# A change to a kernel

A Trainium2 kernel in raw Bass. Each change is traced through the code before it is run; then its result is given, and at the end why.

## The inputs

From the reference program:

~~~python
kernel_name = 'mk_early_fusion_embed_d1_tok_img768_r4_804004'
~~~

The reference program's inputs, by name, type and shape:

~~~text
x: float32 [64, 3, 64, 64]
x_txt: int32 [64, 77]
mask_BS_i1_0: int32 [64, 77]
pos_BS: int32 [64, 77]
mask_BS_i0_1: int32 [64, 77]
itok_BS_0_3: int32 [64, 77]
itok_BS_0_9: int32 [64, 77]
L0_tok_W: float32 [192, 768]
L0_tok_b: float32 [192]
L0_txt_W_word: float32 [30522, 192]
L0_txt_W_type: float32 [2, 192]
L0_txt_W_pos: float32 [128, 192]
L0_txt_W_match_ent: float32 [2, 192]
L0_txt_W_sf_ent: float32 [4, 192]
L0_txt_W_match_tok: float32 [2, 192]
L0_txt_W_sf_tok: float32 [4, 192]
L0_txt_W_etype: float32 [10, 192]
L0_txt_W_atype_ent: float32 [2, 192]
L0_txt_W_amatch: float32 [4, 192]
L0_txt_ln_gamma: float32 [192]
L0_txt_ln_beta: float32 [192]
L0_attn_w_qkv: float32 [192, 768]
L0_attn_temp: float32 [12, 1]
L0_attn_w_out: float32 [768, 192]
L0_attn_b_out: float32 [192]
L0_ffn_P: float32 [8, 192, 16]
L0_ffn_C: float32 [8, 64, 16]
L0_ffn_W1: float32 [8, 64, 16, 32]
L0_ffn_b1: float32 [8, 64, 32]
L0_ffn_W2: float32 [8, 64, 32, 16]
L0_ffn_b2: float32 [8, 64, 16]
L0_ffn_G1: float32 [128, 64]
L0_ffn_g1b: float32 [64]
L0_ffn_G2: float32 [64, 192]
L0_ffn_g2b: float32 [192]
~~~

## The kernel

This version passes the check below. Parts that the changes do not touch are left out, as marked.

~~~python
from contextlib import ExitStack
import numpy as np
import concourse.bass as bass
from concourse import mybir
from concourse.alu_op_type import AluOpType as ALU
ACT = mybir.ActivationFunctionType
AX = mybir.AxisListType
F32 = mybir.dt.float32
BF16 = mybir.dt.bfloat16
I32 = mybir.dt.int32
B = 64
NI, NT = 16, 77
N = NI + NT
TOK = B * N
D = 192
D1 = D - 128
KIN = 768
KC = KIN // 128
JJ = 11
TT = 112
SMALL = 26
HEADS, DH = 12, 64
INNER = HEADS * DH
CH = INNER // 128
UB = 4
UT = UB * N
ST = 124
SUB = UT // ST
UNITS = B // UB
S, R, M, H, G = 8, 16, 64, 32, 64
E = S * M
TN = 496
TILES = TOK // TN
TSUB = TN // ST
EB, KH = M // 16, H // 8
PAIRS = S // 2
BLOCKS = 2 * EB
QUADS = BLOCKS * PAIRS
ZP = [0, 0, 0, 1, 1, 2]
WP = [0, 1, 2, 0, 1, 0]
ZROWS = 6 * R + 3
SENTINEL = -3.0e38
LATE = 28200
ARENA = 38840
# ... lines 45 to 70 stand in the diff
    with ExitStack() as ctx:
        def sem(name):
            return ctx.enter_context(nc.semaphore(name))
        def sb(name, shape, dt=F32):
            return ctx.enter_context(nc.sbuf_tensor(name, shape, dt))
        h0 = nc.dram_tensor("h0_scratch", (TOK, D), F32, kind="Internal").ap()
        h1d = nc.dram_tensor("h1_scratch", (TOK, D), F32, kind="Internal").ap()
        zq = nc.dram_tensor("z_parts", (3, S * R, TOK), BF16, kind="Internal").ap()
        bq = nc.dram_tensor("bias_codes", (S * R, TOK), F32, kind="Internal").ap()
        gq = nc.dram_tensor("gates", (E, TOK), F32, kind="Internal").ap()
        ident = sb("ident", [128, 128])
        w1s = sb("w1_stack", [ZROWS, E * H], BF16)
        w2p = sb("w2_pad", [128, S * 16, 32])
        b2p = sb("b2_pad", [128, PAIRS, 32])
        g1w = sb("g1w", [128, G])
        g1b = sb("g1b", [G, 1])
        g2w = sb("g2w", [G + 1, D])
        arena = sb("arena", [128, ARENA])
        class Carver:
            def __init__(self, start=0, end=ARENA):
                self.at, self.end = start, end
            def __call__(self, rows, shape, dt=F32):
                words = int(np.prod(shape)) * (2 if dt == BF16 else 4)
                words = -(-words // 4)
                ap = arena[0:rows, self.at:self.at + words]
                self.at += words
                assert self.at <= self.end, self.at
                if dt != F32:
                    ap = ap.bitcast(dt)
                if len(shape) > 1:
                    names = "abcd"[:len(shape)]
# ... lines 102 to 112 stand in the diff
        w1f = cr(128, [2048])
        w1r = cr(128, [2048])
        b1r = cr(32, [512])
        w2f = cr(128, [EB, S, KH * R])
        wtok = c1(128, [KC, D])
        tokb = c1(1, [D])
        ones_row = c1(1, [128])
        wpos = c1(128, [D])
        wsmall = c1(SMALL, [D])
        rowidx = c1(SMALL, [1])
        iota_i = c1(128, [1], I32)
        iota_f = c1(128, [1])
        widx = c1(TT, [JJ * 4], I32)
        wnow = c1(TT, [2, 4], I32)
        pos_ids = c1(128, [B * NT], I32)
        small_ids = c1(SMALL, [B * NT], I32)
        word = c1(TT, [2, 4, D])
        ohp = c1(128, [2, 4, TT])
        ohs = c1(SMALL, [2, 4, TT])
        emb = c1(TT, [2, 4 * D])
        tst = c1(TT, [4, 6])
        tmv = c1(TT, [4, 2])
        tve = c1(TT, [4])
        trs = c1(TT, [4])
        tneg = c1(TT, [4])
        mhalf = c1(TT, [4])
        tnorm = c1(TT, [2, 4, D])
        tgam = c1(TT, [D])
# ... lines 141 to 144 left out
        b1f = c1(32, [EB, 128])
# ... lines 146 to 161 left out
        attended_end = c2.at
# ... lines 163 to 182 left out
        prc = c2(128, [1])
        pi = c2(128, [N + 1])
        pss = c2(128, [1])
        pse = c2(128, [1])
        rsc = c2(128, [CH, UB])
        dots = c2(128, [CH, UB])
        dsc = c2(128, [CH, UB])
        dmi = c2(128, [CH, UB])
        natt = c2(128, [CH, UB])
        h1 = c2(ST, [SUB, D])
        zf = c2(128, [UT])
        zr = c2(128, [UT])
        zh = c2(128, [3, UT], BF16)
        sc = c2(ST, [SUB, S, M + 8])
        v8 = c2(ST, [SUB, S, 8])
        v4 = c2(ST, [SUB, S, 8])
        mr = c2(ST, [SUB, S, M + 8])
        sd = c2(ST, [SUB, E])
        se = c2(ST, [SUB, E])
        gu = c2(ST, [SUB, E])
        gs = c2(ST, [SUB, S])
        gr = c2(ST, [SUB, S])
        gg = c2(ST, [SUB, E])
        ct = Carver(LATE, LATE + 3 * 1024 + 3 * 256)
        gh = ct(128, [4, UT])
        bt = ct(128, [UT])
        c3 = Carver()
        gst = c3(128, [2, PAIRS, TN])
# ... lines 211 to 217 stand in the diff
        y1 = c3(G + 1, [TN])
        bias_t = c3(128, [TN])
        h1t = c3(ST, [TSUB, D])
        outt = c3(ST, [2, TSUB, D])
        s_w = sem("weights_loaded")
        s_w1f, s_w2f, s_b2f = sem("w1_raw_loaded"), sem("w2_raw_loaded"), sem("b2_raw_loaded")
        s_const = sem("pool_constants")
        s_cstd = sem("dve_constants")
        s_zero = sem("constants_zeroed")
        s_wc, s_ws = sem("w1_cast_to_part"), sem("w1_rest_taken")
        s_bc = sem("b2_placed")
        s_w2c = sem("w2_placed")
        s_stack = sem("w1_stack_written")
        s_xt = sem("patches_loaded")
        s_tl = sem("text_tables_loaded")
        s_ix = sem("word_ids_loaded")
        s_tneg, s_xm = sem("means_negated"), sem("mean_taken_off")
        s_word = [sem("words_gathered0"), sem("words_gathered1")]
        s_oh, s_tps, s_emb, s_tst = sem("onehots_made"), sem("table_rows_summed"), sem("emb_summed"), sem("text_stats")
        s_tmv, s_tve, s_trs, s_tn = sem("text_moments"), sem("text_var_eps"), sem("text_rstd"), sem("text_normed")
        s_tmul, s_to = sem("text_scaled"), sem("text_ready")
        s_todma = [sem("text_stored0"), sem("text_stored1")]
        s_ips, s_iev = sem("image_summed"), sem("image_copied")
        s_idma = [sem("image_stored0"), sem("image_stored1")]
        s_w2l = sem("attention_weights_loaded")
        s_c2 = sem("attention_constants")
        s_c2d = sem("attention_constants_dve")
        s_x0, s_xr, s_xb = sem("x0_loaded"), sem("residual_loaded"), sem("residual_biased")
# ... lines 246 to 254 left out
        s_nm, s_inv, s_L = sem("norms_floored"), sem("norms_inverted"), sem("head_weights")
        s_lg, s_lt, s_lm, s_pe = sem("logits"), sem("logits_tempered"), sem("logits_max"), sem("logits_exp")
        s_pr, s_pi, s_ps, s_pse, s_pix = (sem("pi_recip"), sem("pi_made"), sem("pi_sum"), sem("pi_sum_eps"),
                                          sem("pi_complete"))
        s_pb = sem("pi_spread")
        s_wpi, s_rsc = sem("w_pi"), sem("pi_scale_copied")
        s_w2pi = sem("w2_pi")
        s_dt, s_ds, s_dm, s_na = sem("dots_summed"), sem("dots_scaled"), sem("dots_negated"), sem("neg_attn")
        s_o, s_hp, s_h1, s_h1d = sem("attended"), sem("out_product"), sem("h1_ready"), sem("h1_stored")
        s_z, s_zf, s_z1, s_zr, s_z2, s_z3, s_zd = (sem("z_product"), sem("z_copied"), sem("z_part1"), sem("z_rest"),
                                                   sem("z_part2"), sem("z_part3"), sem("z_stored"))
        s_sp, s_sc, s_v8, s_v4, s_mr = (sem("scores"), sem("scores_copied"), sem("top8"), sem("top4"),
                                        sem("chosen_marked"))
        s_sd, s_se, s_gu, s_gs, s_gr, s_gg = (sem("scores_shifted"), sem("scores_exp"), sem("gates_raw"),
                                              sem("gates_summed"), sem("gates_recip"), sem("gates_ready"))
        s_gt, s_gc, s_gd = sem("gates_transposed"), sem("gates_copied"), sem("gates_stored")
        s_gl = [sem(f"gates_loaded{q}") for q in range(2)]
        s_zl = [sem(f"codes_loaded{q}") for q in range(2)]
        s_ones = sem("one_rows_set")
        s_hp1, s_hid = sem("hidden_product"), sem("hidden_gelu")
        s_gat, s_pg = sem("hidden_gated"), sem("hidden_gated_by_pool")
        s_code, s_comb = sem("chunk_decoded"), sem("code_copied")
        s_f1, s_y1, s_f2, s_out = sem("g1_product"), sem("g1_gelu"), sem("g2_product"), sem("out_added")
        s_h1l, s_od = sem("h1_loaded"), [sem("out_stored0"), sem("out_stored1")]
        def wait_apart(eng, *waits):
            held = [(sm, v if isinstance(v, int) else eng.to_reg(v)) for sm, v in waits]
            if any(not isinstance(v, int) for _, v in held):
# ... lines 282 to 288 stand in the diff
            return (s * KH + k) * EB + hb
        h0_b = h0.rearrange("(b n) d -> b n d", b=B)
        h0_u = h0.rearrange("(u s p) d -> u p s d", s=SUB, p=ST)
        h1_u = h1d.rearrange("(u s p) d -> u p s d", s=SUB, p=ST)
        h1_t = h1d.rearrange("(u s p) d -> u p s d", s=TSUB, p=ST)
        out_t = t["out"].rearrange("b n d -> (b n) d").rearrange("(u s p) d -> u p s d", s=TSUB, p=ST)
        gq_w = gq.rearrange("(q e) t -> e q t", e=128)
        gq_r = gq.rearrange("(j o m) t -> o m j t", j=PAIRS, o=2)
        zq_r = zq.rearrange("p (j o r) t -> p o r j t", j=PAIRS, o=2)
        def units_first(ap, e):
            return ap.rearrange("p (e k m h) -> p e k h m", e=EB, k=KH, m=16)[:, e]
        def stacked(ap, e):
            return ap.rearrange("p (k h e m) -> p e k h m", e=EB, k=KH, m=16)[:, e]
        s_wnow = sem("word_indices_placed")
        s_bp, s_bt, s_bd, s_bl = (sem("bias_product"), sem("bias_copied"), sem("bias_stored"),
                                  sem("bias_loaded"))
        s_cb = sem("bias_added")
        def stage1_over(eng):
            eng.wait_ge(s_todma[0], 64 * 6)
            eng.wait_ge(s_todma[1], 64 * 5)
            eng.wait_ge(s_idma[0], 16 * 4)
            eng.wait_ge(s_idma[1], 16 * 4)
            eng.wait_ge(s_ws, 2)
            eng.wait_ge(s_bc, 1)
            eng.wait_ge(s_w2c, 1)
        def has(u):
            return not isinstance(u, int) or 0 <= u < UNITS
# ... lines 316 to 321 left out
        block = ctx.enter_context(nc.Block())
        @block.sync
        def _(sp):
# ... lines 325 to 327 left out
            sp.dma_start(pos_ids, t["pos_ids"][0:1, :].to_broadcast([128, B * NT])).then_inc(s_tl, 16)
            sp.dma_start(wpos, t["w_pos"]).then_inc(s_tl, 16)
            sp.dma_start(wsmall, t["w_small"]).then_inc(s_tl, 16)
            sp.dma_start(tgam, t["gamma"][0:1, :].to_broadcast([TT, D])).then_inc(s_tl, 16)
            sp.dma_start(tbet, t["beta"][0:1, :].to_broadcast([TT, D])).then_inc(s_tl, 16)
# ... lines 333 to 335 left out
            for s in range(S):
                sp.dma_start(b1f[KH * s:KH * s + KH],
                             t["b1"][16 * s:16 * s + 16].rearrange("(e k) x -> k e x", e=EB)).then_inc(s_w1f, 16)
            sp.dma_start(b2f, t["b2"]).then_inc(s_b2f, 16)
            sp.dma_start(g1w[:], t["g1"]).then_inc(s_w, 16)
            sp.dma_start(g1b[:], t["g1b"]).then_inc(s_w, 16)
            sp.dma_start(g2w[0:G], t["g2"]).then_inc(s_w, 16)
            sp.dma_start(g2w[G:G + 1], t["g2b"]).then_inc(s_w, 16)
# ... lines 344 to 346 left out
            sp.dma_start(bout, t["b_out"][0:1, :].to_broadcast([ST, D])).then_inc(s_w2l, 16)
# ... lines 348 to 363 left out
            w2_from = t["w2"].rearrange("(m g a) (s e x) -> a e g m s x", m=16, a=2, s=S, e=EB)
            for a in range(2):
                for e in range(EB):
                    for g in range(EB):
# ... lines 368 to 406 left out
            for i in range(6):
                sp.dma_start(w1s[R * i:R * i + R].rearrange("r (s x) -> r s x", s=S),
                             w1h[:, WP[i]]).then_inc(s_stack, 16)
            for p in range(3):
                sp.dma_start(w1s[6 * R + p:6 * R + p + 1], b1h[:, p]).then_inc(s_stack, 16)
# ... lines 412 to 417 left out
            def load_codes(tile, half):
                for i in range(6):
                    sp.dma_start(zst[R * i:R * i + R, half],
                                 zq_r[ZP[i], half, :, :, bass.ds(tile * TN, TN)]).then_inc(s_zl[half], 16)
            def load_gates(tile, o):
                for h in range(2):
                    sp.dma_start(gst[64 * h:64 * h + 64, o],
                                 gq_r[o, :, :, bass.ds(tile * TN, TN)]).then_inc(s_gl[o], 16)
# ... lines 426 to 435 left out
            def load_bias(tile):
                wait_apart(sp, (s_cb, tile))
                sp.dma_start(bias_t, bq[:, bass.ds(tile * TN, TN)]).then_inc(s_bl, 16)
            def load_h1(tile):
                wait_apart(sp, (s_out, TSUB // 2 * tile))
                sp.dma_start(h1t, h1_t[tile]).then_inc(s_h1l, 16)
            def store_out(tile, par):
                wait_apart(sp, (s_out, TSUB // 2 * (tile + 1)))
# ... lines 444 to 448 left out
            def refill(tile, o):
                wait_apart(sp, (s_hp1, DUOS * (tile - 1) + DUOS // 2 * (o + 1)))
                load_codes(tile, o)
                last = DUOS // 2 * (o + 1) - 1
                wait_apart(sp, (s_gat, dve_gated(tile - 1, last)), (s_pg, pool_gated(tile - 1, last)))
# ... lines 454 to 456 left out
            with sp.Fori(0, (TILES - 2) // 2) as i:
# ... lines 458 to 464 left out
            load_bias(TILES - 1)
            store_out(TILES - 2, 0)
            load_h1(TILES - 1)
            store_out(TILES - 1, 1)
            for par in range(2):
                wait_apart(sp, (s_od[par], 16 * (TILES // 2 + 1)))
        @block.gpsimd
        def _(pool):
# ... lines 473 to 532 left out
            def shift(u, s):
                pool.wait_ge(s_v8, SUB * u + s + 1)
                wait(pool, s_se, SUB * u)
                p_.tensor_tensor(sd[:, s].rearrange("p (a b) -> p a b", a=S), sc[:, s, :, 0:M],
                                 v8[:, s, :, 0:1].to_broadcast([ST, S, M]), ALU.subtract).then_inc(s_sd, 1)
            def gates(u, s):
                pool.wait_ge(s_gr, SUB * u + s + 1)
                wait(pool, s_gt, SUB * u)
                p_.tensor_tensor(gg[:, s].rearrange("p (a b) -> p a b", a=S),
                                 gu[:, s].rearrange("p (a b) -> p a b", a=S),
                                 gr[:, s].unsqueeze(2).to_broadcast([ST, S, M]), ALU.mult).then_inc(s_gg, 1)
            def w2_pi(u, c):
                pool.wait_ge(s_wpi, CH * u + c + 1)
                p_.tensor_tensor(w2pi[:, c], wpi[:, c], wv[:, c], ALU.mult).then_inc(s_w2pi, 1)
            def attended(u, c):
# ... lines 548 to 551 left out
                p_.tensor_tensor(o, o, natt[:, c].unsqueeze(2).to_broadcast([128, UB, N]), ALU.mult).then_inc(s_o, 1)
            def residual_biased(u):
                pool.wait_ge(s_xr, 16 * (u + 1))
                wait(pool, s_h1, u)
                p_.tensor_tensor(xb, xr, bout.unsqueeze(1).to_broadcast([ST, SUB, D]), ALU.add).then_inc(s_xb, 1)
            def pass_pool(i):
                a, b, g = i, i - 1, i - 2
                if has(g):
                    rstd("G", g, EPS_LN)
# ... lines 561 to 597 left out
            p_.memset(y1[G:G + 1], 1.0).then_inc(s_ones, 1)
            def gate_duo(tile, duo):
                quad, a = divmod(duo, 2)
                block, j = divmod(quad, PAIRS)
                if duo == first_pool[block // EB]:
                    pool.wait_ge(s_gl[block // EB], 32 * (tile + 1))
                if first_of_half_block(duo, POOL_DUOS):
                    wait(pool, s_code, QUADS * tile + PAIRS * (block - 2) + 2 * a + 2)
                pool.wait_ge(s_hid, DUOS * tile + duo + 1)
                p_.tensor_tensor(gated[:, block % 2, j, 2 * a:2 * a + 2], hid[:, POOL_DUOS.index(duo) % 2],
                                 gst[:, block // EB, j].unsqueeze(1).to_broadcast([128, 2, TN]),
                                 ALU.mult).then_inc(s_pg, 1)
            def add_bias(tile):
                wait_apart(pool, (s_comb, tile + 1), (s_bl, 16 * (tile + 1)))
                p_.tensor_tensor(code, comb, bias_t, ALU.add).then_inc(s_cb, 1)
            first_pool = [min(d for d in POOL_DUOS if d >= DUOS // 2 * o) for o in range(2)]
            def pool_tile(tile, first):
                for duo in POOL_DUOS:
                    gate_duo(tile, duo)
                    if duo == BIAS_AFTER and not first:
                        add_bias(tile - 1)
            pool_tile(0, True)
            with pool.Fori(1, TILES) as tile:
                pool_tile(tile, False)
            add_bias(TILES - 1)
        @block.scalar
        def _(act):
            a_ = nc.scalar
            def image(k):
                act.wait_ge(s_ips, k + 1)
                wait(act, s_idma[k % 2], 16 * (k // 2))
                a_.copy(img[:, k % 2], banks[k % 2][:, 0:D]).then_inc(s_iev, 1)
                act.wait_ge(s_iev, k + 1)
                act.dma_start(h0_b[8 * k:8 * k + 8, 0:NI, :], img[:, k % 2]).then_inc(s_idma[k % 2], 16)
            def mean_off(jj):
                act.wait_ge(s_tneg, jj + 1)
                wait(act, s_tmul, jj - 1)
                for bb in range(4):
                    last = a_.activation(tnorm[:, jj % 2, bb], emb[:, jj % 2, D * bb:D * bb + D], ACT.Identity,
                                         bias=tneg[:, bb:bb + 1])
                last.then_inc(s_xm, 1)
            def b2_placed():
                for o in range(2):
                    rows = slice(64 * o, 64 * o + 64)
                    last = a_.copy(b2p[rows, :, 16 * o:16 * o + 16], b2f[rows])
                last.then_inc(s_bc, 1)
            for jj in range(JJ):
# ... lines 645 to 651 left out
                if jj == 7:
                    act.wait_ge(s_w1f, 16 * (S + 1))
                    for e in range(EB):
                        a_.copy(stacked(w1h[:, 0], e), units_first(w1f, e))
                    a_.copy(b1h[:, 0].rearrange("p (h x) -> p h x", h=8),
# ... lines 657 to 660 left out
                if jj == 8:
                    act.wait_ge(s_w2f, 16 * 2 * EB * EB)
                    w2v = w2f.rearrange("p g (j o) (k r) -> p g o j k r", o=2, r=R)
                    w2o = w2p[:].rearrange("p (j o k g) c -> p g o j k c", j=PAIRS, o=2, k=KH)
                    for g in range(EB):
                        for o in range(2):
                            last = a_.copy(w2o[:, g, o, :, :, 16 * o:16 * o + 16], w2v[:, g, o])
                    last.then_inc(s_w2c, 1)
                if jj == 9:
                    act.wait_ge(s_ws, 1)
                    a_.copy(w1h[:, 1], w1r)
                    a_.copy(b1h[:, 1], b1r).then_inc(s_wc, 1)
            stage1_over(act)
            def xT(k, u):
                act.wait_ge(s_tp[k], u + 1)
                a_.copy(xt0[k], banks[0][:, 0:UT])
                a_.copy(xt1[k], banks[1][0:D1, 0:UT]).then_inc(s_xt_[k], 1)
            def w_copy(u, c):
                act.wait_ge(s_wp, CH * u + c + 1)
                wait(act, s_w2pi, CH * (u - 1) + c + 1)
                src = pair0[:, c % 2, 0:UT]
                a_.copy(wv[:, c], src).then_inc(s_wv, 1)
                for b in range(UB):
                    last = a_.activation(wsq[:, c, N * b:N * b + N], src[:, N * b:N * b + N], ACT.Square,
                                         accum_out=n2[:, c, b:b + 1])
                last.then_inc(s_wsq, 1)
            def copy_bias(u):
                act.wait_ge(s_bp, u + 1)
                wait(act, s_bd, 16 * u)
                a_.copy(bt, pair1[:, 0, 0:UT]).then_inc(s_bt, 1)
            def z_copies(u):
# ... lines 692 to 694 left out
                a_.copy(zf, pair1[:, 1, 0:UT]).then_inc(s_zf, 1)
                a_.copy(zh[:, 0], pair1[:, 1, 0:UT]).then_inc(s_z1, 1)
            def z_part2(u):
                act.wait_ge(s_zr, u + 1)
                a_.copy(zh[:, 1], zr).then_inc(s_z2, 1)
            def scores_copy(u, s):
# ... lines 701 to 703 left out
                a_.copy(sc[:, s, :, 0:M], banks[2][0:ST, :].rearrange("p (a b) -> p a b", a=S)).then_inc(s_sc, 1)
            def logits_exp(u):
                act.wait_ge(s_lm, u + 1)
                a_.activation(pe_, lg, ACT.Exp, bias=nmax, accum_out=psm).then_inc(s_pe, 1)
            def scores_exp(u, s):
                act.wait_ge(s_sd, SUB * u + s + 1)
                wait(act, s_gu, SUB * u)
                a_.activation(se[:, s], sd[:, s], ACT.Exp).then_inc(s_se, 1)
            def gates_copy(u, s):
# ... lines 713 to 716 left out
                a_.copy(gh[:, :, ST * s:ST * s + ST],
                        gt_bank(s)[:, 0:4 * ST].rearrange("p (a b) -> p a b", a=4)).then_inc(s_gc, 1)
            def pass_act(i):
# ... lines 720 to 722 left out
                if has(g):
                    xT("G", g)
# ... lines 725 to 730 left out
                        if c < SUB:
                            scores_copy(g, c)
                        if c == 1:
                            z_part2(g)
                            scores_exp(g, 0)
                        if c == 4:
                            scores_exp(g, 1)
                if has(g - 1):
                    copy_bias(g - 1)
                if has(g):
                    scores_exp(g, 2)
                    gates_copy(g, 0)
                if has(a):
                    logits_exp(a)
                if has(g):
                    gates_copy(g, 1)
                    gates_copy(g, 2)
            for i in range(4):
                if i == 2:
                    act.wait_ge(s_stack, 16 * 9)
                pass_act(i)
            with act.Fori(4, UNITS) as i:
                pass_act(i)
            for i in range(UNITS, UNITS + 2):
                pass_act(i)
            copy_bias(UNITS - 1)
            stage2_over(act)
            act.wait_ge(s_ones, 2)
# ... lines 759 to 777 stand in the diff
                    gelu(tile, duo)
                    if not first:
                        if duo == 9:
                            copy_code(tile - 1)
                        if duo == 2 * OUT1_AT + 5:
                            gelu_out(tile - 1)
            tile_act(0, True)
            with act.Fori(1, TILES) as tile:
                tile_act(tile, False)
            copy_code(TILES - 1)
            gelu_out(TILES - 1)
        @block.vector
        def _(dve):
            v_ = nc.vector
            v_.memset(ident[:], 0.0)
            v_.memset(tempc, 0.0)
            v_.memset(cbd, 0.0)
            v_.memset(maskh, 1.0)
            v_.memset(headsel, 0.0)
            v_.memset(b2p[:], 0.0)
            v_.memset(w2p[:], 0.0).then_inc(s_zero, 1)
            dve.wait_ge(s_const, 1)
            v_.tensor_copy(iota_f, iota_i).then_inc(s_cstd, 1)
            dve.wait_ge(s_tl, 16 * 7)
            v_.tensor_scalar(small_ids[0:2], small_ids[0:2], 0, None, ALU.is_gt).then_inc(s_cstd, 1)
            dve.wait_ge(s_cstd, 2)
            def onehots(jj, par):
# ... lines 805 to 809 left out
            def scaled(jj, par):
                dve.wait_ge(s_xm, jj + 1)
                dve.wait_ge(s_trs, jj + 1)
                for bb in range(4):
                    last = v_.scalar_tensor_tensor(out=tmul[:, bb], in0=tnorm[:, par, bb], scalar=trs[:, bb:bb + 1],
                                                   in1=tgam, op0=ALU.mult, op1=ALU.mult)
                last.then_inc(s_tmul, 1)
            def shifted(jj, par):
                dve.wait_ge(s_tmul, jj + 1)
                wait(dve, s_todma[par], use_count(jj, par))
                v_.tensor_tensor(tout[:, par], tmul, tbet.unsqueeze(1).to_broadcast([TT, 4, D]),
                                 ALU.add).then_inc(s_to, 1)
            def use_count(jj, par):
                if isinstance(jj, int):
                    return 64 * (jj // 2)
                return 32 * (jj - par)
            def text_step(jj, par):
                old = not isinstance(jj, int) or jj > 0
                if not isinstance(jj, int) or jj + 1 < JJ:
                    onehots(jj + 1, 1 - par)
                dve.wait_ge(s_tps, jj + 1)
                if isinstance(jj, int):
# ... lines 832 to 834 left out
                v_.tensor_tensor(emb[:, par].rearrange("p (a b) -> p a b", a=2),
                                 (pair0, pair1)[par][0:TT, :, 0:2 * D],
# ... lines 837 to 850 left out
                v_.tensor_scalar(tneg, tmv[:, :, 0], -1.0, None, ALU.mult).then_inc(s_tneg, 1)
# ... lines 852 to 860 left out
            for e in range(EB):
# ... lines 862 to 885 left out
            def norm(k, u, src, s):
# ... lines 887 to 889 left out
                one = v_.tensor_scalar(xn[k][:, s], src[:, s], mv[k][:, s, 0:1], rs[k][:, s:s + 1],
                                       ALU.subtract, ALU.mult)
# ... lines 892 to 907 left out
            def raw(u, s):
# ... lines 909 to 912 left out
                v_.scalar_tensor_tensor(out=gu[:, s].rearrange("p (a b) -> p a b", a=S), in0=mr[:, s, :, 0:M],
                                        scalar=CHOSEN, in1=se[:, s].rearrange("p (a b) -> p a b", a=S),
                                        op0=ALU.is_equal, op1=ALU.mult).then_inc(s_gu, 1)
# ... lines 916 to 924 left out
            def pi_made(u):
                dve.wait_ge(s_pr, u + 1)
                v_.tensor_scalar(pi[:, 0:N], pe_, prc, None, ALU.mult).then_inc(s_pi, 1)
# ... lines 928 to 936 left out
            def w_pi(u, c):
                dve.wait_ge(s_pb, CH * u + c + 1)
                pb = pair0[:, c % 2, 0:UB * (N + 1)].rearrange("p (b n) -> p b n", b=UB)
                v_.tensor_tensor(wpi[:, c].rearrange("p (b n) -> p b n", b=UB),
                                 wv[:, c].rearrange("p (b n) -> p b n", b=UB), pb[:, :, 0:N],
                                 ALU.mult).then_inc(s_wpi, 1)
# ... lines 943 to 947 left out
            def neg_attn(u):
                dve.wait_ge(s_dt, CH * (u + 1))
                dve.wait_ge(s_rsc, CH * (u + 1))
                v_.tensor_tensor(dsc, dots, rsc, ALU.mult).then_inc(s_ds, 1)
                dve.wait_ge(s_ds, u + 1)
                v_.tensor_scalar(dmi, dsc, -1.0, -1.0, ALU.mult, ALU.add).then_inc(s_dm, 1)
# ... lines 954 to 961 left out
            def head_weights(u):
                dve.wait_ge(s_inv, u + 1)
                for b in range(UB):
                    last = v_.tensor_tensor(lsel[:, b, :, 0:HEADS], maskh,
                                            inv[:, :, b:b + 1].to_broadcast([128, CH, HEADS]), ALU.mult)
                last.then_inc(s_L, 1)
            def logits_max(u):
                dve.wait_ge(s_lg, u + 1)
                v_.tensor_scalar(lg, pair1[:, 0, 0:N], tempc, None, ALU.mult).then_inc(s_lt, 1)
                dve.wait_ge(s_lt, u + 1)
                v_.tensor_reduce(nmax, lg, AX.X, ALU.max, negate=True).then_inc(s_lm, 1)
            def residual(u, half):
                if half == 0:
# ... lines 975 to 977 left out
                    v_.tensor_tensor(h1[:, 0:2], banks[3][0:ST, 0:2 * D].rearrange("p (a b) -> p a b", a=2),
                                     xb[:, 0:2], ALU.add)
                else:
                    v_.tensor_tensor(h1[:, 2], banks[2][0:ST, 0:D], xb[:, 2], ALU.add).then_inc(s_h1, 1)
            def pass_dve(i):
# ... lines 983 to 985 left out
                if has(g):
                    bn_aggr("G", g)
                if has(b):
                    w_pi(b, 1)
                if has(g):
                    for s in range(SUB):
                        norm("G", g, h1, s)
                if has(g) and not has(b):
                    v_.memset(zst[96:ZROWS], 1.0).then_inc(s_ones, 1)
# ... lines 995 to 1046 left out
                    pi_complete(a)
                if has(a + 1):
                    for s in range(SUB):
                        norm("A", a + 1, x0, s)
                if has(b):
                    residual(b, 0)
                    residual(b, 1)
                if has(b):
                    dve.wait_ge(s_h1, b + 1)
                    bn_stats("G", b, h1)
            dve.wait_ge(s_x0, 16)
            bn_stats("A", 0, x0)
            bn_aggr("A", 0)
            for s in range(SUB):
                norm("A", 0, x0, s)
            for i in range(4):
                pass_dve(i)
            with dve.Fori(4, UNITS - 1) as i:
                pass_dve(i)
            for i in range(UNITS - 1, UNITS + 2):
                pass_dve(i)
            stage2_over(dve)
            first_dve = [min(d for d in DVE_LIST if d >= DUOS // 2 * o) for o in range(2)]
            def gate_duo(tile, duo):
                quad, a = divmod(duo, 2)
                block, j = divmod(quad, PAIRS)
                if duo == first_dve[block // EB]:
                    dve.wait_ge(s_gl[block // EB], 32 * (tile + 1))
# ... lines 1075 to 1083 stand in the diff
                    dve.wait_ge(s_h1l, 16 * (tile + 1))
                    if isinstance(tile, int):
                        dve.wait_ge(s_od[par], 16 * (tile // 2 + 1))
# ... lines 1087 to 1093 stand in the diff
                    if duo not in POOL_DUOS:
                        gate_duo(tile, duo)
                    if not first:
                        for half in range(2):
                            if duo == 2 * OUT2_AT[half] + 3:
                                add_out(tile - 1, half, 1 - par)
            tile_dve(0, 0, True)
            with dve.Fori(0, (TILES - 2) // 2) as i:
                for k in range(2):
                    tile_dve(2 * i + 1 + k, 1 - k, False)
            tile_dve(TILES - 1, 1, False)
            add_out(TILES - 1, 0, 1)
            add_out(TILES - 1, 1, 1)
        @block.tensor
        def _(pe):
            t_ = nc.tensor
            def image(k):
                wait(pe, s_iev, k - 1)
                for c in range(KC):
                    t_.matmul(banks[k % 2][:, 0:D], xt[:, c, 128 * k:128 * k + 128], wtok[:, c],
                              start=(c == 0), stop=False)
                t_.matmul(banks[k % 2][:, 0:D], ones_row, tokb, start=False, stop=True).then_inc(s_ips, 1)
            def tables(jj, par):
                pe.wait_ge(s_oh, jj + 1)
                wait(pe, s_emb, jj - 1)
                for bb in range(4):
                    o = (pair0, pair1)[par][0:TT, bb // 2, D * (bb % 2):D * (bb % 2) + D]
                    t_.matmul(o, ohp[:, par, bb], wpos, start=True, stop=False)
                    last = t_.matmul(o, ohs[:, par, bb], wsmall, start=False, stop=True)
# ... lines 1123 to 1140 left out
            def transposes(k, u, other_done):
                pe.wait_ge(s_xn[k], u + 1)
                wait(pe, *other_done)
                for s in range(SUB):
                    t_.transpose(banks[0][:, ST * s:ST * s + ST], xn[k][:, s, 0:128], ident[0:ST, 0:ST])
                    last = t_.transpose(banks[1][0:D1, ST * s:ST * s + ST], xn[k][:, s, 128:D],
                                        ident[0:ST, 0:ST])
                last.then_inc(s_tp[k], 1)
            def w_product(u, c):
# ... lines 1150 to 1155 left out
                o = pair0[:, c % 2, 0:UT]
                t_.matmul(o, wq0[:, 128 * c:128 * c + 128], xt0["A"], start=True, stop=False)
                t_.matmul(o, wq1[:, 128 * c:128 * c + 128], xt1["A"], start=False, stop=True).then_inc(s_wp, 1)
            def bias(u):
                pe.wait_ge(s_gc, SUB * (u + 1))
                wait(pe, s_lt, u + 3 if has(u + 2) else UNITS)
                for j in range(PAIRS):
                    mm = t_.matmul(pair1[32 * j:32 * j + 32, 0, 0:UT], b2p[:, j], gh[:, j], start=True, stop=True)
                mm.then_inc(s_bp, 1)
            def z_product(u):
                pe.wait_ge(s_xt_["G"], u + 1)
                wait(pe, s_gc, SUB * u)
                t_.matmul(pair1[:, 1, 0:UT], pz0, xt0["G"], start=True, stop=False)
                t_.matmul(pair1[:, 1, 0:UT], pz1, xt1["G"], start=False, stop=True).then_inc(s_z, 1)
            def scores(u, s):
# ... lines 1171 to 1174 left out
                t_.matmul(banks[2][0:ST, :], zf[:, ST * s:ST * s + ST], cbd, start=True, stop=True).then_inc(s_sp, 1)
            def logits(u):
                pe.wait_ge(s_L, u + 1)
                wait(pe, s_bt, u - 2)
                for b in range(UB):
                    for c in range(CH):
                        last = t_.matmul(pair1[32 * b:32 * b + 32, 0, 0:N], lsel[:, b, c],
                                         wsq[:, c, N * b:N * b + N], start=(c == 0), stop=(c == CH - 1))
                last.then_inc(s_lg, 1)
            def spread_pi(u, c):
# ... lines 1185 to 1189 left out
                for b in range(UB):
                    last = t_.matmul(pair0[:, c % 2, (N + 1) * b:(N + 1) * (b + 1)], headsel[:, b, c],
                                     pi, start=True, stop=True)
                last.then_inc(s_pb, 1)
            def gates_transposed(u, s):
                pe.wait_ge(s_z1, u + 1)
                pe.wait_ge(s_gg, SUB * u + s + 1)
                for q in range(4):
                    last = t_.transpose(gt_bank(s)[:, ST * q:ST * q + ST], gg[:, s, 128 * q:128 * q + 128],
                                        ident[0:ST, 0:ST])
                last.then_inc(s_gt, 1)
            def out_product(u, s):
# ... lines 1202 to 1206 left out
                o = banks[3][0:ST, D * s:D * s + D] if s < 2 else banks[2][0:ST, 0:D]
                for c in range(CH):
                    last = t_.matmul(o, wpi[:, c, ST * s:ST * s + ST], wout[:, c], start=(c == 0), stop=(c == CH - 1))
                if s == 2:
                    last.then_inc(s_hp, 1)
            def pass_pe(i):
# ... lines 1213 to 1222 left out
                if has(g):
                    transposes("G", g, (s_xt_["A"], a + 1) if has(a) else gates_read)
# ... lines 1225 to 1231 left out
                        w_product(a, c)
                    if has(g) and c < SUB:
                        scores(g, c)
                if has(g - 1):
                    bias(g - 1)
                if has(b):
                    out_product(b, 0)
                if has(g):
                    gates_transposed(g, 0)
                if has(a):
                    logits(a)
                if has(b):
                    out_product(b, 1)
                if has(g):
                    gates_transposed(g, 1)
                if has(b):
                    out_product(b, 2)
                if has(g):
                    gates_transposed(g, 2)
            for i in range(4):
                pass_pe(i)
            with pe.Fori(4, UNITS) as i:
                pass_pe(i)
            for i in range(UNITS, UNITS + 2):
                pass_pe(i)
            bias(UNITS - 1)
            pe.wait_ge(s_bt, UNITS)
            pe.wait_ge(s_gc, SUB * UNITS)
# ... lines 1260 to 1276 stand in the diff
                if k % 2 == 0:
                    needed = 2 * (PAIRS * block + PAIRS - 1) + k // 2
                    pe.wait_ge(s_gat, dve_gated(tile, needed))
                    pe.wait_ge(s_pg, pool_gated(tile, needed))
                if k == 0 and block == 0:
                    wait(pe, s_comb, tile)
                o, eb = divmod(block, EB)
                for j in range(PAIRS):
                    mm = t_.matmul(code_bank[32 * j:32 * j + 32, 0:TN], w2p[:, chunk(2 * j + o, eb, k)],
# ... lines 1286 to 1302 stand in the diff
                def hidden_ahead(quad, ahead):
                    duo = 2 * quad + ahead
                    if duo < DUOS:
                        hidden(tile, duo)
                    elif not last:
                        hidden(tile + 1, duo - DUOS)
                def decode_next(quad):
                    block, k = divmod(quad - PAIRS, KH)
                    if block >= 0:
                        decode(tile, block, k)
                    elif not first:
                        decode(tile - 1, BLOCKS - 1, k)
                for quad in range(QUADS):
                    hidden_ahead(quad, AHEAD)
                    hidden_ahead(quad, AHEAD + 1)
# ... lines 1318 to 1327 stand in the diff
            with pe.Fori(1, TILES - 1) as tile:
                tile_pe(tile, False, False)
# ... lines 1330 to 1338 stand in the diff
    a = {k: np.ascontiguousarray(v) for k, v in inputs.items()}
    def ids(x):
        return x.reshape(4, 16, 11, 7).transpose(2, 0, 1, 3)
    m10, m01 = a["mask_BS_i1_0"], a["mask_BS_i0_1"]
    i3, i9 = a["itok_BS_0_3"], a["itok_BS_0_9"]
    tables = [("L0_txt_W_type", m10), ("L0_txt_W_match_tok", m10), ("L0_txt_W_match_ent", m01),
              ("L0_txt_W_sf_tok", i3), ("L0_txt_W_sf_ent", i3), ("L0_txt_W_etype", i9),
              ("L0_txt_W_atype_ent", m10)]
    rows = [a[n].shape[0] for n, _ in tables]
    arrays = {
        "x": a["x"].reshape(64, 3, 4, 16, 4, 16).transpose(1, 3, 5, 0, 2, 4).reshape(768, 1024),
        "tok_w": a["L0_tok_W"].T,
        "tok_b": a["L0_tok_b"].reshape(1, -1),
        "word_ids": ids(a["x_txt"]).transpose(2, 3, 0, 1).reshape(112, 44),
        "pos_ids": ids(a["pos_BS"]).reshape(1, -1),
        "small_ids": np.concatenate([np.repeat(ids(i).reshape(1, -1), r, 0) for (_, i), r in zip(tables, rows)]),
        "row_index": np.concatenate([np.arange(r) for r in rows]).astype(np.float32).reshape(-1, 1),
        "w_word": a["L0_txt_W_word"],
        "w_pos": a["L0_txt_W_pos"],
        "w_small": np.concatenate([a[n] for n, _ in tables]),
        "gamma": a["L0_txt_ln_gamma"].reshape(1, -1),
        "beta": a["L0_txt_ln_beta"].reshape(1, -1),
        "w_qkv": a["L0_attn_w_qkv"],
        "temp": a["L0_attn_temp"],
        "w_out": a["L0_attn_w_out"],
        "b_out": a["L0_attn_b_out"].reshape(1, -1),
        "pz": a["L0_ffn_P"].transpose(1, 0, 2).reshape(192, 128),
# ... lines 1366 to 1385 left out
~~~

## The check

Each version is built for the chip and then run in the instruction-level simulator with its race detector on. The run must end, and the outputs must be finite and agree with the reference within bounds. A version can fail by a data race, a semaphore race, a deadlock, NaN or inf, wrong values, a read of memory that it has not written, or a refusal by the build. The simulator fills memory that was never written with NaN and refuses most reads of bytes that still belong to an earlier tile.

## Change 1, to the kernel above

~~~diff
--- before.py
+++ after.py
@@ -45,26 +45,48 @@
 CHOSEN = 3.0e38
 EPS_TXT, EPS_LN = 1e-12, 1e-5
 DUOS = 2 * QUADS
-POOL_DUOS = [d for d in range(DUOS) if d % 11 in (2, 5, 8, 10) and d != 32]
+POOL_DUOS = [d for d in range(DUOS) if d % 3 == 0]
 DVE_LIST = [d for d in range(DUOS) if d not in POOL_DUOS]
-DVE_DUOS = len(DVE_LIST)
-RING = [d % 3 for d in range(DUOS - 4)] + [0, 1, 0, 2]
+SPLIT = [d for d in DVE_LIST if d % 2 == 0]
+DVE_GATES = len(DVE_LIST) + len(SPLIT)
+RING = 7
 AHEAD = 4
 BIAS_AFTER = 10
 OUT1_AT, OUT2_AT = 8, (11, 13)
+def ring_slots():
+    slots = []
+    for d in range(DUOS):
+        slots += [(d, 0), (d, 1)]
+        for q, name in ((OUT1_AT, "f1"), (OUT2_AT[0], "f2_0"), (OUT2_AT[1], "f2_1")):
+            if d == 2 * q + AHEAD + 1:
+                slots.append((name, 0))
+    return slots + [None] * (-len(slots) % RING)
+SLOTS = ring_slots()
+SLOT_OF = {x: i for i, x in enumerate(SLOTS) if x}
 def wait(eng, sem, value):
     if isinstance(value, int) and value <= 0:
         return
     eng.wait_ge(sem, value)
-def dve_gated(tile, duo):
-    return DVE_DUOS * tile + sum(d not in POOL_DUOS for d in range(duo + 1))
+def dve_gated(tile, duo, piece=1):
+    before = sum(1 + (d in SPLIT) for d in DVE_LIST if d < duo)
+    own = 0 if duo not in DVE_LIST else 1 + piece if duo in SPLIT else 1
+    return DVE_GATES * tile + before + own
 def pool_gated(tile, duo):
     return len(POOL_DUOS) * tile + sum(d <= duo for d in POOL_DUOS)
-def same_buffer_before(tile, duo):
-    for d in range(duo - 1, -1, -1):
-        if RING[d] == RING[duo]:
-            return tile, d
-    return tile - 1, max(d for d in range(DUOS) if RING[d] == RING[duo])
+def bank_of(x):
+    return SLOT_OF[x] % RING
+def issue_order(duo):
+    first, second = bank_of((duo, 0)), bank_of((duo, 1))
+    return (0, 1) if first < second else (1, 0)
+def bank_user_before(tile, x):
+    at = SLOT_OF[x] - RING
+    while True:
+        if at < 0:
+            at, tile = at + len(SLOTS), tile - 1
+        user = SLOTS[at]
+        if user and not (isinstance(tile, int) and tile <= 0 and isinstance(user[0], str)):
+            return tile, user
+        at -= RING
 def first_of_half_block(duo, mine):
     return not any(d in mine for d in range(duo - duo % 8 + duo % 2, duo, 2))
 def build(nc, t):
@@ -102,11 +124,10 @@
                     ap = ap.rearrange(f"p ({' '.join(names)}) -> p {' '.join(names)}",
                                       **{n: k for n, k in zip(names, shape)})
                 return ap
-        pair2 = ctx.enter_context(nc.psum_tensor("pair2", [128, 2, 512], F32))
-        banks = [pair2[:, 0], pair2[:, 1]]
-        pair0 = ctx.enter_context(nc.psum_tensor("pair0", [128, 2, 512], F32))
-        pair1 = ctx.enter_context(nc.psum_tensor("pair1", [128, 2, 512], F32))
-        banks += [ctx.enter_context(nc.psum_tensor(f"bank{i}", [128, 512], F32)) for i in range(6, 8)]
+        ring = ctx.enter_context(nc.psum_tensor("ring", [128, RING, 512], F32))
+        code_bank = ctx.enter_context(nc.psum_tensor("code", [128, 512], F32))
+        pair0, pair1 = ring[:, 0:2], ring[:, 2:4]
+        banks = [ring[:, 4], ring[:, 5], ring[:, 6], code_bank]
         c1 = Carver(0, LATE)
         xt = c1(128, [KC, B * NI])
         cr = Carver(c1.at - KC * B * NI, c1.at + 512)
@@ -211,7 +232,6 @@
         zst = c3(ZROWS, [2, PAIRS, TN], BF16)
         assert c3.at <= attended_end
         hid = c3(128, [2, 2, TN])
-        hidv = c3(128, [3, 2, TN])
         gated = c3(128, [2, PAIRS, KH, TN])
         comb = c3(128, [TN])
         code = c3(128, [TN])
@@ -282,7 +302,9 @@
                 eng.wait_ge(s_const, 1)
             for sm, v in held:
                 wait(eng, sm, v)
-        ring, code_bank, out_bank = (pair0, pair1, pair2), banks[3], banks[2]
+        def duo_banks(duo):
+            low, high = sorted((bank_of((duo, 0)), bank_of((duo, 1))))
+            return ring[:, low:high + 1:high - low, 0:TN]
         def gt_bank(s):
             return (banks[0], banks[1], pair1[:, 1])[s]
         def chunk(s, hb, k):
@@ -759,19 +781,18 @@
             act.wait_ge(s_w, 64)
             def gelu(tile, duo):
                 act.wait_ge(s_hp1, DUOS * tile + duo + 1)
-                product = ring[RING[duo]][:, :, 0:TN]
+                product = duo_banks(duo)
                 if duo in POOL_DUOS:
                     wait(act, s_pg, pool_gated(tile, duo) - 2)
                     a_.activation(hid[:, POOL_DUOS.index(duo) % 2], product, ACT.Gelu_apprx_tanh).then_inc(s_hid, 1)
                 else:
-                    wait(act, s_gat, dve_gated(tile, duo) - 3)
-                    a_.activation(hidv[:, DVE_LIST.index(duo) % 3], product, ACT.Gelu_apprx_tanh).then_inc(s_hid, 1)
+                    a_.activation(product, product, ACT.Gelu_apprx_tanh).then_inc(s_hid, 1)
             def copy_code(tile):
                 act.wait_ge(s_code, QUADS * (tile + 1))
                 a_.copy(comb, code_bank[:, 0:TN]).then_inc(s_comb, 1)
             def gelu_out(tile):
                 act.wait_ge(s_f1, tile + 1)
-                a_.activation(y1[0:G], out_bank[0:G, 0:TN], ACT.Gelu_apprx_tanh,
+                a_.activation(y1[0:G], ring[0:G, bank_of(("f1", 0)), 0:TN], ACT.Gelu_apprx_tanh,
                               bias=g1b[:]).then_inc(s_y1, 1)
             def tile_act(tile, first):
                 for duo in range(DUOS):
@@ -1075,9 +1096,14 @@
                 if first_of_half_block(duo, DVE_LIST):
                     wait(dve, s_code, QUADS * tile + PAIRS * (block - 2) + 2 * a + 2)
                 dve.wait_ge(s_hid, DUOS * tile + duo + 1)
-                v_.tensor_tensor(gated[:, block % 2, j, 2 * a:2 * a + 2], hidv[:, DVE_LIST.index(duo) % 3],
-                                 gst[:, block // EB, j].unsqueeze(1).to_broadcast([128, 2, TN]),
-                                 ALU.mult).then_inc(s_gat, 1)
+                if duo in SPLIT:
+                    for k in issue_order(duo):
+                        v_.tensor_tensor(gated[:, block % 2, j, 2 * a + k], duo_banks(duo)[:, k],
+                                         gst[:, block // EB, j], ALU.mult).then_inc(s_gat, 1)
+                else:
+                    v_.tensor_tensor(gated[:, block % 2, j, 2 * a:2 * a + 2], duo_banks(duo),
+                                     gst[:, block // EB, j].unsqueeze(1).to_broadcast([128, 2, TN]),
+                                     ALU.mult).then_inc(s_gat, 1)
             def add_out(tile, half, par):
                 dve.wait_ge(s_f2, 2 * tile + half + 1)
                 if half == 0:
@@ -1087,7 +1113,7 @@
                     else:
                         wait(dve, s_od[par], 8 * (tile - par) + 16)
                 v_.tensor_tensor(outt[:, par, 2 * half:2 * half + 2],
-                                 out_bank[0:ST, 0:2 * D].rearrange("p (a b) -> p a b", a=2),
+                                 ring[0:ST, bank_of((f"f2_{half}", 0)), 0:2 * D].rearrange("p (a b) -> p a b", a=2),
                                  h1t[:, 2 * half:2 * half + 2], ALU.add).then_inc(s_out, 1)
             def tile_dve(tile, par, first):
                 for duo in range(DUOS):
@@ -1260,17 +1286,28 @@
             pe.wait_ge(s_stack, 16 * 9)
             pe.wait_ge(s_ones, 1)
             pe.wait_ge(s_w, 64)
+            def bank_free(tile, x):
+                before, (user, piece) = bank_user_before(tile, x)
+                if user == "f1":
+                    wait(pe, s_y1, before)
+                elif user == "f2_0":
+                    wait(pe, s_out, 2 * before - 1)
+                elif user == "f2_1":
+                    wait(pe, s_out, 2 * before)
+                elif user in POOL_DUOS:
+                    wait(pe, s_hid, DUOS * before + user + 1)
+                else:
+                    wait(pe, s_gat, dve_gated(before, user, piece))
             def hidden(tile, duo):
                 quad, a = divmod(duo, 2)
                 block, j = divmod(quad, PAIRS)
                 o, hb = divmod(block, EB)
                 if duo % (DUOS // 2) == 0:
                     pe.wait_ge(s_zl[o], 96 * (tile + 1))
-                before = same_buffer_before(tile, duo)
-                wait(pe, s_hid, DUOS * before[0] + before[1] + 1)
-                for k in range(2):
+                for piece, k in enumerate(issue_order(duo)):
+                    bank_free(tile, (duo, piece))
                     x = chunk(2 * j + o, hb, 2 * a + k) * 128
-                    mm = t_.matmul(ring[RING[duo]][:, k, 0:TN], w1s[:, x:x + 128], zst[:, o, j],
+                    mm = t_.matmul(duo_banks(duo)[:, k], w1s[:, x:x + 128], zst[:, o, j],
                                    start=True, stop=True)
                 mm.then_inc(s_hp1, 1)
             def decode(tile, block, k):
@@ -1286,17 +1323,20 @@
                                    gated[:, block % 2, j, k], start=(block == 0 and k == 0),
                                    stop=(block == BLOCKS - 1 and k == KH - 1), skip_group_check=True)
                 mm.then_inc(s_code, 1)
-            def out1(tile):
+            def out1(tile, during):
+                if during is not None:
+                    bank_free(during, ("f1", 0))
                 pe.wait_ge(s_cb, tile + 1)
                 pe.wait_ge(s_h1l, 16 * (tile + 1))
-                t_.matmul(out_bank[0:G, 0:TN], g1w[:], code, start=True, stop=True).then_inc(s_f1, 1)
-            def out2(tile, half):
+                t_.matmul(ring[0:G, bank_of(("f1", 0)), 0:TN], g1w[:], code, start=True, stop=True).then_inc(s_f1, 1)
+            def out2(tile, half, during):
+                at = (f"f2_{half}", 0)
+                if during is not None:
+                    bank_free(during, at)
                 pe.wait_ge(s_y1, tile + 1)
-                if half == 1:
-                    pe.wait_ge(s_out, 2 * tile + 1)
                 for k in range(2):
                     x = ST * (2 * half + k)
-                    mm = t_.matmul(out_bank[0:ST, D * k:D * k + D], y1[:, x:x + ST], g2w[:],
+                    mm = t_.matmul(ring[0:ST, bank_of(at), D * k:D * k + D], y1[:, x:x + ST], g2w[:],
                                    start=True, stop=True)
                 mm.then_inc(s_f2, 1)
             def tile_pe(tile, first, last):
@@ -1318,10 +1358,10 @@
                     decode_next(quad)
                     if not first:
                         if quad == OUT1_AT:
-                            out1(tile - 1)
+                            out1(tile - 1, tile)
                         for half in range(2):
                             if quad == OUT2_AT[half]:
-                                out2(tile - 1, half)
+                                out2(tile - 1, half, tile)
             for duo in range(AHEAD):
                 hidden(0, duo)
             tile_pe(0, True, False)
@@ -1330,9 +1370,9 @@
             tile_pe(TILES - 1, False, True)
             for k in range(KH):
                 decode(TILES - 1, BLOCKS - 1, k)
-            out1(TILES - 1)
-            out2(TILES - 1, 0)
-            out2(TILES - 1, 1)
+            out1(TILES - 1, None)
+            out2(TILES - 1, 0, None)
+            out2(TILES - 1, 1, None)
 def kernel(**inputs):
     import concourse.bacc as bacc
     from concourse.bass_utils import run_bass_kernel_spmd as run
~~~

### Trace

1. Hunks in diff order.
 - Constants: `POOL_DUOS` becomes `d % 3 == 0`; `SPLIT`, `DVE_GATES`, `RING = 7`, `ring_slots`, `SLOTS` and `SLOT_OF` are new; `BIAS_AFTER = 10` stays as a context line.
 - Helpers: `dve_gated` gets a piece; `bank_of`, `issue_order` and `bank_user_before` replace `same_buffer_before`.
 - PSUM: three pairs and two banks become `ring` (7 banks) plus `code_bank`; `pair0`, `pair1` and `banks` become views.
 - SBUF: `hidv` is removed.
 - `duo_banks` is new; `out_bank` is gone.
 - ACT: `gelu` writes DVE duos back in place in PSUM; `gelu_out` reads the f1 bank.
 - DVE: gates read PSUM, split in two for `SPLIT`; `add_out` reads an f2 bank.
 - PE: `bank_free`; `hidden`, `out1` and `out2` wait per bank; calls gain a `during` argument.

2. Constants. M=64, H=32, S=8 give EB=4, KH=4, PAIRS=4, BLOCKS=8, QUADS=32, DUOS=64. TOK=64*93=5952, TILES=12. POOL_DUOS = 0, 3, 6, 9, 12, ..., 63, which is 22 duos. DVE_LIST has 42, SPLIT (even, not a multiple of 3) has 21, so DVE_GATES=63.

3. Slots. Duo d ≤ 21 takes slots 2d and 2d+1. f1 follows duo 2*8+5=21 at slot 44, bank 2. Duos 22 to 27 take 2d+1 and 2d+2, and f2_0 is slot 57, bank 1. Duos 28 to 31 take 2d+2 and 2d+3, and f2_1 is slot 66, bank 3. Later duos take 2d+3 and 2d+4, so duo 63 has 129 and 130. Two `None` entries make 133 = 19*7, so a step of 7 keeps the bank across tiles.
 PE issues `hidden` for 2*quad+4 and 2*quad+5 before `out1` at quad 8, that is duo 21. Quads 11 and 13 give 27 and 31. The slot order matches the issue order.

4. Does a wrapped duo break? Duo 3 has slots 6 and 7, banks 6 and 0. `low, high` = 0, 6 and `ring[:, 0:7:6]` selects banks 0 and 6. `issue_order` returns (1, 0), so piece 0 writes k=1, bank 6. Its user is a pool duo. A split gate walks the same `issue_order`, so `1 + piece` names the right increment. This closes.

5. Are bank waits counted correctly? For a DVE split duo 2, piece 0: `before` is 1 (duo 1, odd and single), own is 1, value 2 in tile 0. DVE increments are duo 1 → 1, duo 2 → 2 and 3. These agree. For user f1 in tile t, `out1(t-1)` is followed by `gelu_out`, leaving `s_y1` = t, and the wait is on `before` = t. For f2_0 the wait is 2t-1, for f2_1 it is 2t; `add_out(t-1, half)` leaves exactly these. In tile 0 the string users are skipped, which is right because no output work runs in the first tile. Wraps from slots 0 to 6 land on late duos, or step from a `None` slot to 124 or 125, never on an output user. This closes.

6. Operands. A gate now has one PSUM input (`duo_banks`) and one SBUF input (`gst`), which the Trainium skill's PSUM page allows on VectorE (at most one tensor input from PSUM). The in-place gelu writes fp32, a 4-byte dtype, by ScalarE, also allowed. GpSimd still reads `hid` in SBUF. PSUM totals 7+1 banks, which is all eight.

7. Pool buffers. `hid` alternates by `POOL_DUOS.index(duo) % 2`, and 22 is even, so the parity holds across tiles. `pool_gated(tile, duo) - 2` releases the gate of two pool duos earlier. This closes.

8. `refill` waits: last=31 gives `dve_gated(tile-1, 31)` with duo 31 odd, own 1; last=63 is a pool duo, own 0, with all 63 DVE increments counted in `before`. Both match.

9. The change of `POOL_DUOS` touches other users of that list. In the Pool loop: `for duo in POOL_DUOS:` / `gate_duo(tile, duo)` / `if duo == BIAS_AFTER and not first:` / `add_bias(tile - 1)`. With `BIAS_AFTER = 10`, does the loop ever have duo equal to 10? Before the change, 10 % 11 = 10 was in (2, 5, 8, 10), so it did. Now the values are 0, 3, 6, 9, 12, ...; 10 % 3 = 1, so 10 is absent. The condition is false in every trip of `pool.Fori(1, TILES)`. The only remaining call is `add_bias(TILES - 1)` after the loop.

10. Consequence in tile 1. `s_cb` is incremented only by `add_bias`, so it is still 0. PE at quad 8 runs `out1(tile - 1, tile)` with tile=1: `bank_free` (f1 at slot 44 follows slot 37, duo 18, a pool duo) waits `s_hid` ≥ 64+19, which ACT can supply. Then `pe.wait_ge(s_cb, tile + 1)` with argument 0 waits for `s_cb` ≥ 1.
 Pool cannot reach its closing `add_bias(11)`: it must first pass the gates of tile 1 and later, each with `pool.wait_ge(s_hid, DUOS * tile + duo + 1)`. PE has issued hiddens only up to duo 21 of tile 1. ACT, after gelu 21, enters `gelu_out(0)`, which waits `s_f1` ≥ 1, incremented by the blocked `out1`. So `s_hid` stops at 64+22=86. Pool finishes duo 21, then needs 64+24+1=89 for duo 24. DVE needs 64+22+1=87 for duo 22. SP's `load_bias(1)` also needs `s_cb` ≥ 1. All are stuck.

11. Could the run be stopped by a race first? In tile 0 each bank is rewritten only after `s_hid` or `s_gat` from its last reader (step 5). The stage 2 to 3 handover now puts duo 3 on bank 6, the former `banks[2]`, read by `residual` and `scores_copy`. PE prints `s_bt`, `s_gc`, `s_stack`, `s_ones` and `s_w` there, and `s_zl` before the first hidden. The body of `stage2_over` and the code around the load of codes are left out, so that order cannot be settled from the printed lines, and no fault is claimed.

12. The tail skips `bank_free` with `None`. `out1(11)` waits `s_cb` ≥ 12, behind all decodes and thus all gates, so banks 1, 2 and 3 would be free. It is never reached.

13. Ranking: the lost `add_bias` calls stop the kernel in tile 1 on every schedule. The ring arithmetic itself holds up. The only other open place is the handover onto bank 6, merely possible. The forecast is a deadlock, with PE waiting on `s_cb` and Pool on `s_hid`.

Verdict before the run: it deadlocks (chance of passing: 3 in 100).

### Result

The version deadlocked.

~~~text
DeadlockException: Deadlock detected!
simulate(): machine quiescent with 8 timeline(s) still parked — deadlock:
  Core 0: PE waits for PL, PL waits for PE.
  The program has branches, so an instruction said to be still to come may never run.
  Core 0: PE is stuck at I-6302 (RegisterAlu, just before kernel.py:1331): bias_added (Sem226) is 0 and must be >= 1. PL I-1404 (TensorTensor, kernel.py:634) would add 1, but comes 40 instructions after I-1317, where PL is stuck.
  Core 0: PL is stuck at I-1317 (RegisterAlu, just before kernel.py:629): chunk_decoded (Sem212) is 37 and must be >= 38. PE I-6141 (Matmult, kernel.py:1322) adds 1 on each pass of its loop, and PE is stuck in that loop at I-6302; 67 more instructions would add to it.
  Core 0: ACT is stuck at I-2302 (Activation, kernel.py:795): g1_product (Sem214) is 0 and must be >= 1. PE I-6304 (Matmult, kernel.py:1331) would add 1, but comes 1 instruction after I-6302, where PE is stuck; 2 more instructions would add to it.
  Core 0: SP is stuck at I-7242 (FusedRegOps, just before kernel.py:460): bias_added (Sem226) is 0 and must be >= 1. PL I-1404 (TensorTensor, kernel.py:634) would add 1, but comes 40 instructions after I-1317, where PL is stuck.
  Core 0: DVE is stuck at I-4131 (TensorTensor, kernel.py:1101): hidden_gelu (Sem209) is 86 and must be >= 87. ACT I-2193 (Activation, kernel.py:787) adds 1 on each pass of it
~~~

## Trying a fix

Steps 9 and 10 found it: BIAS_AFTER = 10 is absent from POOL_DUOS, so bias_added stays 0 where PE and SP need 1. Pool's printed wait is chunk_decoded 37 against 38, at duo 24, ahead of the s_hid wait the trace named. Duo 9 is on Pool's list.

~~~diff
--- before.py
+++ after.py
@@ -52,5 +52,5 @@
 RING = 7
 AHEAD = 4
-BIAS_AFTER = 10
+BIAS_AFTER = 9
 OUT1_AT, OUT2_AT = 8, (11, 13)
 def ring_slots():
~~~

Pool now calls add_bias(tile - 1) after duo 9. Its s_comb comes from copy_code after gelu 9, which needs only the decodes through quad 3; hiddens 10 and 11 need no later Pool gate. PE's out1 at quad 8 is then fed. The later ring waits at quads 11 and 13 count through. The new risk is small; a race or a wrong value hidden beyond tile 1, in unprinted lines or the ring, remains possible. Chance of passing: 90 in 100.

The patched version passed the check.

The pass confirms that a Pool duo in `BIAS_AFTER` feeds `s_cb` in every tile; the patched version was not run on a chip. It cures the fault and keeps the whole change. `add_bias` stands one duo earlier than at 10, so Pool takes the wait on `s_comb` before its gate for duo 12. By the printed lines `BIAS_AFTER = 12` would serve too, untested here: it precedes duo 21.

## Why change 1 failed

The deciding rule is in the code: a call guarded by equality with a loop variable runs only if the constant is among the values walked. Before the change, residue 10 modulo 11 put duo 10 on Pool's list. A chip would hang too: the Trainium skill's page on debugging hangs names unsatisfiable semaphore waits as a cause (not run).

The trace in hindsight. The forecast was right, and step 9 decided it.

Step 10 names the wrong wait in "Pool finishes duo 21, then needs 64+24+1=89 for duo 24": `gate_duo` tests `s_code` before `s_hid`, and Pool stood at the first of them. Step 13 repeats it in "Pool on `s_hid`". The cycle that closes first is thus PE on `s_cb` and Pool on `s_code`, with no part in it for ACT; PE, ACT, DVE and SP stand at the waits that step 10 gives them.

Step 11 left the handover onto bank 6 open. The patched version keeps duo 3 on that bank, and its run passed with the race detector on, so the check finds no fault there. The slot counts of step 3 hold.

To carry over. When a list of indices that a loop walks is re-chosen, check every constant compared with the loop variable for membership in the new list, above all where the guarded call is the only in-loop increment of a semaphore.
